# A change to a kernel

A Trainium2 kernel in raw Bass. Each change is traced through the code before it is run; then its result is given, and at the end why.

## The inputs

From the reference program:

~~~python
kernel_name = 'mk_seq_preln_d1_jaxref_r8_7ce3b1'
~~~

The reference program's inputs, by name, type and shape:

~~~text
L0_attn_x: float32 [4, 1024, 128]
L0_attn_Wqkv: float32 [128, 384]
L0_attn_Wout: float32 [128, 128]
L0_ffn_group_centroids: float32 [8, 128]
L0_ffn_expert_centroids: float32 [32, 128]
L0_ffn_bias: float32 [32]
L0_ffn_wg: float32 [32, 128, 256]
L0_ffn_wu: float32 [32, 128, 256]
L0_ffn_wd: float32 [32, 256, 128]
L0_ffn_sg: float32 [128, 256]
L0_ffn_su: float32 [128, 256]
L0_ffn_sd: float32 [256, 128]
~~~

## The kernel

This version passes the check below. Parts that the changes do not touch are left out, as marked.

~~~python
from collections import namedtuple
from contextlib import ExitStack
import concourse.bass as bass
from concourse import mybir
F32 = mybir.dt.float32
F32R = mybir.dt.float32r
BF16 = mybir.dt.bfloat16
U32 = mybir.dt.uint32
ALU = mybir.AluOpType
ACT = mybir.ActivationFunctionType
AX = mybir.AxisListType
P = 128
H, DH, WIN = 16, 8, 64
HALF = DH // 2
STRIP = 64
NS = P // STRIP
NG = H // NS
Q_HI, Q_MID, Q_LO = slice(0, 7, 3), slice(1, 5, 3), slice(2, 3)
K_HI, K_MID, K_LO = slice(0, 3), slice(3, 5), slice(6, 7)
PEN_ROW = 7 * DH
NU = H // 4
NEG = -1e30
NE, NGR, TOPG, TOPK = 32, 8, 4, 4
EPG = NE // NGR
FF = 256
EPS = 1e-5
# ... lines 27 to 29 left out
def constants(N, T):
    import numpy as np
    cap = max(1, int(N / NE * TOPK * 1.25))
# ... lines 33 to 37 left out
    pen = np.zeros((P, N // P), np.float32)
# ... lines 39 to 44 left out
    for part in range(3):
# ... lines 46 to 59 left out
    at, where = 0, {}
# ... lines 61 to 64 left out
def block_kernel(nc, x, w_qkv, w_out, group_c, expert_c, bias, w_g, w_u, w_d, s_g, s_u, s_d, const, out, where, cap):
    BT, T, D = x.shape
    N = BT * T
    NT = N // P
    NSLOT = NE * cap
    ST = cap // P
    SPAN = P + WIN
    ROW = D + 1
    OOB = float(1 << 20)
    QK_SCALE = float(DH) ** -0.5
# ... lines 75 to 82 left out
    with ExitStack() as ctx:
# ... lines 84 to 87 left out
        bank = [ctx.enter_context(nc.psum_tensor(f"bank{i}", [P, 512], F32)) for i in range(8)]
        x_all = sb("x_all", [P, NT, D])
# ... lines 90 to 92 left out
        def field(name):
            at, n = where[name]
# ... lines 95 to 97 left out
        pen = field("pen")
        ident = field("ident")
        numbers = field("numbers")
        pair = field("pair").rearrange("p (t k) -> p t k", k=TOPK)
        wqkv = sb("wqkv", [P, 3 * D])
        wout = sb("wout", [P, D])
        ident_b = sb("ident_b", [P, P], BF16)
        before_b = sb("before_b", [P, P], BF16)
        ones_b = sb("ones_b", [P, P], BF16)
        maskq_b = sb("maskq_b", [P, P], BF16)
        comb_st = sb("comb_st", [P, H, P], BF16)
        comb_mv = sb("comb_mv", [P, 2, P], BF16)
# ... lines 110 to 115 left out
        st1 = sb("st1", [P, 6])
        st2 = sb("st2", [P, 6])
        mv1 = sb("mv1", [P, 2, 2])
        mv2 = sb("mv2", [P, 2, 2])
        pin = sb("pin", [P, 2, 3])
        pout = sb("pout", [P, 2, 3])
        ve = sb("ve", [P, 2])
        xn = sb("xn", [P, 2, D])
        xnT = sb("xnT", [P, 2, P])
        ra = sb("ra", [P, 2 * D])
        rb = sb("rb", [P, 2 * D])
        rr = sb("rr", [P, 2, 2 * D])
        r1 = sb("r1", [P, 2 * D])
        qk = sb("qk", [P, 2, 2, H, 8, DH], BF16)
        qT = sb("qT", [P, 2, NG, P], BF16)
        kT = sb("kT", [P, 2, NG, SPAN], BF16)
        v_cur = sb("v_cur", [P, 2, H, 32])
        v_mix = sb("v_mix", [P, 2, H, 32])
        mx = sb("mx", [P, 2, H])
        nm = sb("nm", [P, H])
        mp = sb("mp", [P, 2, 3, H], BF16)
        pt = sb("pt", [P, 2, NU, 512])
        pvT = sb("pvT", [P, 2, 512])
        rec = sb("rec", [P, H])
        on = sb("on", [P, 2, D])
        oT = sb("oT", [P, 2, P])
        xfe = sb("xfe", [P, 2, TOPK, ROW])
        xfT = sb("xfT", [P, 2, P])
        sc = sb("sc", [P, NGR + NE])
# ... lines 145 to 152 left out
        ei8 = sb("ei8", [P, 8], U32)
        ed4 = sb("ed4", [P, 2, TOPK])
        ex4 = sb("ex4", [P, 2, TOPK])
        exs = sb("exs", [P, 2, 1])
        exr = sb("exr", [P, 1])
        oh = sb("oh", [P, TOPK, NE])
        msel = sb("msel", [P, 2, NE], BF16)
        macc = sb("macc", [P, 2, NE], BF16)
        ohp = sb("ohp", [P, TOPK, NE])
        posk = sb("posk", [P, TOPK])
        keep = sb("keep", [P, TOPK])
        slotf = sb("slotf", [P, TOPK])
# ... lines 165 to 188 left out
        S = namedtuple("Semaphores", names)(*[sem(n) for n in names])
# ... lines 190 to 195 left out
        def wait(eng, s, value):
            if not (isinstance(value, int) and value < 1):
                eng.wait_ge(s, value)
        def hold(eng):
            eng.nop(nofuse=True)
# ... lines 201 to 273 left out
        def _(pool):
# ... lines 275 to 284 left out
            def step(tau, tn, tf, tp, ts, tw, tr):
                if tf is not None:
# ... lines 287 to 290 left out
                    g.tensor_tensor(rr[:, b], ra[:, :], rb[:, :], ALU.add).then_inc(S.rope_r, 1)
                if tr is not None:
                    pool.wait_ge(S.xfT_evac, tr.n + 1)
                    hold(pool)
                    g.tensor_copy(xfT_all[:, bass.ts(tr.n, P)], xfT[:, tr.b]).then_inc(S.xfT_kept, 1)
                if tf is not None:
                    pool.wait_ge(S.split_mid, 2 * tf.n + 2)
                    r = r1[:, :].rearrange("p (w h d) -> p w h d", w=2, h=H)
                    g.tensor_tensor(qk[:, b, 0, :, 2, :], r[:, 0], qk[:, b, 0, :, 4, :], ALU.subtract)\
                     .then_inc(S.split_lo, 1)
                    g.tensor_tensor(qk[:, b, 1, :, 6, :], r[:, 1], qk[:, b, 1, :, 4, :], ALU.subtract)\
                     .then_inc(S.split_lo, 1)
                if tw is not None or tn is not None:
                    lo, hi = (0 if tn is not None else 1), (3 if tw is not None else 1)
                    c = tn.b if tn is not None else tw.b
                    if tn is not None:
                        pool.wait_ge(S.ln1, 3 * tn.n + 3)
                    if tw is not None:
                        pool.wait_ge(S.ln2, 6 * tw.n + 6)
# ... lines 310 to 313 left out
                if tw is not None:
                    wait(pool, dispatched[tw.b], 16 * TOPK * tw.half)
# ... lines 316 to 318 left out
                if tr is not None:
                    if isinstance(tr.n, int) and tr.n == 0:
                        pool.wait_ge(S.filled, 16 * NE)
                    pool.wait_ge(S.slot_ready, tr.n + 1)
                    pool.wait_ge(S.xfe_id, tr.n + 1)
                    pool.wait_ge(S.xf_ready, tr.n + 1)
# ... lines 325 to 331 left out
            pool.wait_ge(S.zeroed, 16 * NT)
            with pool.Fori(0, NE // 2) as i:
                for c in range(2):
# ... lines 335 to 337 left out
                    hold(pool)
                    for j in range(ST):
                        g.indirect_dma_start(
                            out=pairs_d, out_offset=bass.IndirectOffsetOnAxis(ap=yidx[:, c, j:j + 1], axis=0),
                            in_=yout[:, c, j, :], in_offset=None, bounds_check=N * TOPK - 1,
                            oob_is_err=False).then_inc(y_sent[c], 16)
        @block.scalar
        def _(act):
            a = nc.scalar
            act.dma_start(cent[0:NGR, :], group_c).then_inc(S.cent_loaded, 16)
            act.dma_start(cent[NGR:NGR + NE, :], expert_c).then_inc(S.cent_loaded, 16)
            act.dma_start(wqkv[:, :], w_qkv).then_inc(S.w_loaded, 16)
            act.dma_start(wout[:, :], w_out).then_inc(S.w_loaded, 16)
            act.dma_start(bias_b[:, :], bias.rearrange("(o e) -> o e", o=1).broadcast_to([P, NE]))\
               .then_inc(S.w_loaded, 16)
            act.dma_start(sgw[:, :], s_g).then_inc(S.w_loaded, 16)
            act.dma_start(suw[:, :], s_u).then_inc(S.w_loaded, 16)
            act.dma_start(sdw[:, :, :], s_d.rearrange("(c p) n -> p c n", c=2)).then_inc(S.w_loaded, 16)
# ... lines 356 to 377 stand in the diff
                    r = rr[:, b].rearrange("p (w h d) -> p w h d", w=2, h=H)
# ... lines 379 to 389 stand in the diff
                    a.copy(pvT[:, ts.b], bank[7][:, :]).then_inc(S.pv_evac, 1)
                if tf is not None:
                    v = bank[4][:, 2 * D:3 * D].rearrange("p (h d) -> p h d", h=H)
                    act.wait_ge(S.rope_ab, 3 * tf.n + 3)
                    wait(act, S.pv_done, tf.n - 1)
                    wait(act, S.v_prev, tf.n - 1)
                    a.copy(v_cur[:, b, :, 0:DH], v).then_inc(S.v_evac, 1)
                    a.copy(v_mix[WIN:P, b, :, 0:DH], v[0:WIN]).then_inc(S.v_evac, 1)
# ... lines 398 to 408 stand in the diff
                     .then_inc(S.qT_evac, 1)
                    act.wait_ge(S.qkT_done, 2 * tf.n + 2)
                    wait(act, S.k_prev, tf.n - 1)
                    a.copy(kT[:, b, :, WIN:SPAN], bank[6][:, :].bitcast(BF16).rearrange("p (g t) -> p g t", g=NG))\
                     .then_inc(S.kT_evac, 1)
            attention_steps(act, step)
            def shared_step(m, _):
                if m is not None:
                    for h in range(2):
                        act.wait_ge(S.sh_gu, 4 * m.n + (2 * h + 1))
                        wait(act, S.sh_down, m.n - 1)
                        a.activation(sact[:, m.b, h], bank[h][:, :], ACT.Silu).then_inc(S.sh_act, 1)
# ... lines 421 to 440 left out
            with act.Fori(0, NT) as t:
                act.wait_ge(S.comb_step, TOPK * (t + 1))
                act.dma_start(out_v[:, bass.ds(t, 1), :], x_all[:, bass.ds(t, 1), :]).then_inc(S.stored, 16)
            act.wait_ge(S.stored, 16 * NT)
        @block.tensor
        def _(pe):
            mm = nc.tensor.matmul
# ... lines 448 to 453 left out
            def step(tau, tn, tf, tp, ts, tw, tr):
                def first_scores(u):
                    s, g4 = u % NS, u // NS * 4
                    bk = bank[u % 2]
                    wait(pe, S.p1_reduced, NU * tp.n + (u - 1) if not isinstance(tp.n, int) or tp.n else u - 1)
                    if u == 1:
                        wait(pe, S.mT_evac, tp.n)
                    mm(bk[:, :].rearrange("p (c j) -> p c j", c=4), ident_b[:, :],
                       maskq_b[:, :].unsqueeze(1).broadcast_to([P, 4, P]), start=True, stop=False,
                       skip_group_check=True)
                    rows = slice(STRIP * s, STRIP * (s + 1))
                    for hb in range(2):
                        for c in range(4):
                            last = mm(bk[hb * WIN:(hb + 1) * WIN, c * P:(c + 1) * P],
                                      qT[rows, tp.b, g4 + c, hb * WIN:(hb + 1) * WIN],
                                      kT[rows, tp.b, g4 + c, hb * WIN:hb * WIN + P], start=False, stop=(c == 3),
                                      skip_group_check=True)
                    last.then_inc(S.p1_scores, 1)
                def second_scores(u):
                    s, g4 = u % NS, u // NS * 4
                    bk = bank[2 + u % 2]
                    wait(pe, S.exp_done, NU * ts.n + (u - 1) if not isinstance(ts.n, int) or ts.n else u - 1)
                    for c in range(4):
                        mm(bk[:, c * P:(c + 1) * P], comb_st[0:WIN + 3 * H, NS * (g4 + c) + s, :],
                           comb_mv[0:WIN + 3 * H, ts.b, :], start=(c == 0), stop=False, skip_group_check=True)
                    rows = slice(STRIP * s, STRIP * (s + 1))
                    for c in range(4):
                        for hb in range(2):
                            at = c * P + hb * WIN
                            last = mm(bk[:, at:at + WIN], kT[rows, ts.b, g4 + c, hb * WIN:hb * WIN + P],
# ... lines 484 to 495 stand in the diff
                    nc.tensor.transpose(bank[5][:, 0:P], xn[:, tf.b], ident[:, :]).then_inc(S.xnT_done, 1)
                if tp is not None:
                    pe.wait_ge(S.qT_evac, tp.n + 1)
# ... lines 499 to 559 stand in the diff
                    pe.wait_ge(S.p1_reduced, NU * tp.n + NU)
                    pe.wait_ge(S.negm, 4 * tp.n + 4)
                    hold(pe)
# ... lines 563 to 580 stand in the diff
                        for gg in range(NG):
                            last = nc.tensor.transpose(
                                bank[5 + w][:, :].bitcast(BF16)[:, gg * P:(gg + 1) * P],
                                qk[:, tf.b, w, NS * gg:NS * (gg + 1)].rearrange("p h c d -> p (h c d)"),
                                ident_b[:, :])
                        last.then_inc(S.qkT_done, 1)
            attention_steps(pe, step)
            pe.wait_ge(S.mT_evac, NT)
            pe.wait_ge(S.v_evac, 2 * NT)
            pe.wait_ge(S.pos_read, NT)
            pe.wait_ge(S.xfT_kept, NT)
            pe.wait_ge(S.x1_ready, NT)
            def shared_step(m, md):
                if m is not None:
                    for h in range(2):
                        cols = slice(h * P, (h + 1) * P)
                        wait(pe, S.sh_act, 2 * m.n + (h - 1) if not isinstance(m.n, int) or m.n else 0)
                        mm(bank[h][:, :], sgw[:, cols], xfT_all[:, bass.ts(m.n, 512)], start=True, stop=True)\
                          .then_inc(S.sh_gu, 1)
                        wait(pe, S.sh_mul, 2 * m.n + (h - 1) if not isinstance(m.n, int) or m.n else 0)
                        mm(bank[2 + h][:, :], suw[:, cols], xfT_all[:, bass.ts(m.n, 512)], start=True, stop=True)\
                          .then_inc(S.sh_gu, 1)
                if md is not None:
                    pe.wait_ge(S.sh_mul, 2 * md.n + 2)
                    wait(pe, S.sh_added, md.n - 1)
                    for j in range(4):
                        for h in range(2):
                            last = mm(bank[4 + md.b][:, j * D:(j + 1) * D], sact[:, md.b, h, j * P:(j + 1) * P],
                                      sdw[:, h, :], start=(h == 0), stop=(h == 1))
                    last.then_inc(S.sh_down, 1)
            lagged_steps(pe, shared_step, N // 512, False)
            pe.wait_ge(S.sh_added, N // 512)
            def expert_step(en, e, ed):
# ... lines 614 to 624 left out
                if ed is not None:
# ... lines 626 to 628 left out
                    for j in range(ST):
                        for h in range(2):
                            last = mm(bank[6 + j // 4][:, j % 4 * D:(j % 4 + 1) * D],
                                      hact[:, ed.b, h, j * P:(j + 1) * P], wdn[:, ed.b, h, :],
                                      start=(h == 0), stop=(h == 1))
                    last.then_inc(S.down_done, 1)
# ... lines 635 to 646 left out
        def _(dve):
            v = nc.vector
            dve.wait_ge(S.const_loaded, 16)
            casts = [
                v.tensor_copy(ident_b[:, :], ident),
                v.tensor_copy(before_b[:, :], field("before")),
# ... lines 653 to 661 left out
                v.memset(macc[:, 0], 0.0),
                v.tensor_copy(kT[:, 0, :, 0:WIN],
                              pen[:, 0:1].unsqueeze(2).broadcast_to([P, NG, WIN])),
# ... lines 665 to 668 left out
            v.memset(qk[:, :, 0, :, 7, 0:1], 1.0).then_inc(S.casts, 1)
            v.memset(v_cur[:, :, :, DH:DH + 1], 1.0).then_inc(S.casts, 1)
            v.memset(v_mix[:, :, :, DH:DH + 1], 1.0).then_inc(S.casts, 1)
            dve.wait_ge(S.cent_len, 3)
            v.tensor_scalar(cent_sq[:, :], cent[:, :], cent_n[:, 2:3], None, ALU.mult).then_inc(S.cent_unit, 1)
            dve.wait_ge(S.centT_done, 1)
            v.tensor_copy(centT[:, :], bank[0][:, 0:NGR + NE]).then_inc(S.centT_evac, 1)
            dve.wait_ge(S.x_loaded, 16)
            dve.wait_ge(S.w_loaded, 16 * 6)
            def step(tau, tn, tf, tp, ts, tw, tr):
                def maxima(u):
                    m = mx[:, tp.b].rearrange("p (g s) -> p g s", s=NS)
                    s, g4 = u % NS, u // NS * 4
# ... lines 682 to 705 stand in the diff
                    z = bank[4][:, 0:2 * D].rearrange("p (h c i) -> p h c i", c=2, i=HALF)
                    zb = rb[:, :].rearrange("p (h c i) -> p h c i", c=2, i=HALF)
                    ct = cos[:, bass.ds(tf.n, 1), :].broadcast_to([P, 4 * H, HALF])
                    stn = sin[:, bass.ds(tf.n, 1), :].broadcast_to([P, 2 * H, HALF])
# ... lines 710 to 832 stand in the diff
                    wait(dve, S.xfT_done, tw.n - 1)
                    v.tensor_scalar(xfe[:, tw.b, :, 0:D], x_all[:, bass.ds(tw.n, 1), :].broadcast_to([P, TOPK, D]),
# ... lines 835 to 860 stand in the diff
            attention_steps(dve, step)
            def shared_step(m, md):
                if m is not None:
                    for h in range(2):
                        dve.wait_ge(S.sh_act, 2 * m.n + (h + 1))
                        dve.wait_ge(S.sh_gu, 4 * m.n + (2 * h + 2))
                        v.tensor_tensor(sact[:, m.b, h], sact[:, m.b, h], bank[2 + h][:, :], ALU.mult)\
                         .then_inc(S.sh_mul, 1)
                if md is not None:
                    dve.wait_ge(S.sh_down, md.n + 1)
                    xs = x_all[:, bass.ds(4 * md.n, 4), :]
                    v.tensor_tensor(xs, xs, bank[4 + md.b][:, :].rearrange("p (t d) -> p t d", d=D), ALU.add)\
                     .then_inc(S.sh_added, 1)
            lagged_steps(dve, shared_step, N // 512, False)
            def expert_step(en, e, ed):
                def times_up(ch):
                    for h in range(2):
# ... lines 878 to 880 left out
                        v.tensor_tensor(hs, hs, bank[4 + h][:, 0:CH], ALU.mult).then_inc(S.h_mul, 1)
# ... lines 882 to 889 left out
                if en is not None:
                    dve.wait_ge(xg_arrived[en.b], 16 * (en.half + 1))
                    wait(dve, S.yidx_ready, en.n - 1)
                    v.tensor_copy(ypair[:, en.b], xg[:, en.b, :, D]).then_inc(S.ypair_ready, 1)
# ... lines 894 to 897 left out
                    v.tensor_copy(xgT[:, en.b, 4 * P:cap], bank[1][:, 0:cap - 4 * P]).then_inc(S.xgT_evac, 1)
            lagged_steps(dve, expert_step, NE, True)
            dve.wait_ge(S.sh_added, N // 512)
            with dve.Fori(0, NT // 4) as i:
                for c in range(4):
                    t = 4 * i + c
                    xt = x_all[:, bass.ds(t, 1), :].rearrange("p o d -> p (o d)")
                    dve.wait_ge(r_arrived[c], 16 * (i + 1))
                    for k in range(TOPK):
                        if k:
                            dve.wait_ge(S.comb_step, TOPK * t + k)
# ... lines 909 to 913 left out
def kernel(**inputs):
# ... lines 915 to 925 left out
    const, where, cap = constants(shape[0] * shape[1], shape[1])
# ... lines 927 to 932 left out
~~~

## The check

Each version is built for the chip and then run in the instruction-level simulator with its race detector on. The run must end, and the outputs must be finite and agree with the reference within bounds. A version can fail by a data race, a semaphore race, a deadlock, NaN or inf, wrong values, a read of memory that it has not written, or a refusal by the build. The simulator fills memory that was never written with NaN and refuses most reads of bytes that still belong to an earlier tile. The race detector takes semaphore waits and drains, with what follows from them, as order. Queue order serves between TensorE's matmuls and transposes, except in the row-tile case below; on another engine it does not order a compute instruction's write after an earlier compute instruction's read, whatever the distance. It also counts as data races, when nothing orders them, two engines on one PSUM bank and 32-partition quadrant, reads included; two matmuls from different row tiles of one tiling mode into one bank and quadrant; and two Pool instructions in which different Q7 cores both read or both write the same 16 partitions, the cores being counted from each operand's start partition. A wait on an engine's compute instruction covers its earlier compute instructions. Most reads of SBUF or PSUM bytes last written under another tensor's name are refused, padding included.

## Change 1, to the kernel above

~~~diff
--- before.py
+++ after.py
@@ -356,22 +356,21 @@
             act.wait_ge(S.cent_loaded, 32)
             a.activation(cent_sq[:, :], cent[:, :], ACT.Square, accum_out=cent_n[:, 0:1]).then_inc(S.cent_sum, 1)
             def step(tau, tn, tf, tp, ts, tw, tr):
-                if ts is not None:
-                    wait(act, S.pv_done, ts.n - 1)
-                    for u in range(NU):
-                        act.wait_ge(S.p2_scores, NU * ts.n + (u + 1))
-                        a.activation(pt[:, ts.b, u], bank[2 + u % 2][:, :], ACT.Exp, scale=QK_SCALE)\
-                         .then_inc(S.exp_done, 1)
+                if tr is not None:
+                    act.wait_ge(S.xfT_done, tr.n + 1)
+                    wait(act, S.router_done, tr.n - 1)
+                    wait(act, S.xfT_kept, tr.n - 1)
+                    a.copy(xfT[:, tr.b], bank[4][:, 3 * D:3 * D + P]).then_inc(S.xfT_evac, 1)
                 if tf is not None:
                     act.wait_ge(S.xnT_done, tf.n + 1)
                     wait(act, S.qkv_done, tf.n - 1)
                     a.copy(xnT[:, tf.b], bank[5][:, 0:P]).then_inc(S.xnT_evac, 1)
-                    b = tf.b
                 if tw is not None:
                     act.wait_ge(S.oT_done, tw.n + 1)
                     wait(act, S.wout_done, tw.n - 1)
                     a.copy(oT[:, tw.b], bank[3][:, 0:P]).then_inc(S.oT_evac, 1)
                 if tf is not None:
+                    b = tf.b
                     act.wait_ge(S.rope_r, tf.n + 1)
                     wait(act, S.qkT_done, 2 * (tf.n - 1))
                     wait(act, S.split_lo, 2 * (tf.n - 1))
@@ -379,11 +378,16 @@
                     for w, part in enumerate((Q_HI, K_HI)):
                         a.copy(qk[:, b, w, :, part, :], r[:, w].unsqueeze(2).broadcast_to([P, H, 3, DH]))\
                          .then_inc(S.split_hi, 1)
-                if tr is not None:
-                    act.wait_ge(S.xfT_done, tr.n + 1)
-                    wait(act, S.router_done, tr.n - 1)
-                    wait(act, S.xfT_kept, tr.n - 1)
-                    a.copy(xfT[:, tr.b], bank[5][:, 0:P]).then_inc(S.xfT_evac, 1)
+                if ts is not None:
+                    wait(act, S.pv_done, ts.n - 1)
+                    for u in range(NU):
+                        act.wait_ge(S.p2_scores, NU * ts.n + (u + 1))
+                        a.activation(pt[:, ts.b, u], bank[2 + u % 2][:, :], ACT.Exp, scale=QK_SCALE)\
+                         .then_inc(S.exp_done, 1)
+                if tr is not None:
+                    act.wait_ge(S.route, 12 * tr.n + 10)
+                    wait(act, S.gate_done, 2 * (tr.n - 1))
+                    a.activation(ex4[:, tr.b], ed4[:, tr.b], ACT.Exp, accum_out=exs[:, tr.b]).then_inc(S.gate_exp, 1)
                 if ts is not None:
                     act.wait_ge(S.pv_done, ts.n + 1)
                     wait(act, S.pvT_done, ts.n - 1)
@@ -398,11 +402,6 @@
                     if not isinstance(tf.n, int) or tf.n:
                         act.wait_ge(S.v_evac, 2 * tf.n)
                         a.copy(v_mix[0:WIN, b, :, 0:DH], v_cur[WIN:P, 1 - b, :, 0:DH]).then_inc(S.v_prev, 1)
-                if tr is not None:
-                    act.wait_ge(S.route, 12 * tr.n + 10)
-                    wait(act, S.gate_done, 2 * (tr.n - 1))
-                    a.activation(ex4[:, tr.b], ed4[:, tr.b], ACT.Exp, accum_out=exs[:, tr.b]).then_inc(S.gate_exp, 1)
-                if tf is not None:
                     wait(act, S.p2_scores, NU * (tf.n - 1))
                     act.wait_ge(S.qkT_done, 2 * tf.n + 1)
                     a.copy(qT[:, b], bank[5][:, :].bitcast(BF16).rearrange("p (g t) -> p g t", g=NG))\
@@ -484,12 +483,29 @@
                                       qT[rows, ts.b, g4 + c, hb * WIN:(hb + 1) * WIN], start=False,
                                       stop=(c == 3 and hb == 1), skip_group_check=True)
                     last.then_inc(S.p2_scores, 1)
-                if ts is not None:
-                    pe.wait_ge(S.mT_evac, ts.n + 1)
-                    wait(pe, S.onorm, ts.n - 1)
-                    wait(pe, S.x1_ready, ts.n - 1)
-                    for u in range(NU):
-                        second_scores(u)
+                def weighted_values(u):
+                    pe.wait_ge(S.exp_done, NU * ts.n + (u + 1))
+                    for c in range(4):
+                        h = NS * (u // NS * 4 + c) + u % NS
+                        for hb in range(2):
+                            vals = (v_cur if hb else v_mix)[:, ts.b, h, :]
+                            at = c * P + hb * WIN
+                            to = h // 4 * P + hb * WIN
+                            last = mm(bank[7][32 * (h % 4):32 * (h % 4 + 1), to:to + WIN], vals,
+                                      pt[:, ts.b, u, at:at + WIN], start=True, stop=True)
+                    return last
+                if tw is not None:
+                    pe.wait_ge(S.pv_evac, tw.n + 1)
+                    pe.wait_ge(S.exp_done, NU * tw.n + NU)
+                    for q in range(4):
+                        last = nc.tensor.transpose(bank[2][:, q * P:(q + 1) * P], pvT[:, tw.b, q * P:(q + 1) * P],
+                                                   ident[:, :])
+                    last.then_inc(S.pvT_done, 1)
+                if tr is not None:
+                    pe.wait_ge(S.xf_ready, tr.n + 1)
+                    pe.wait_ge(S.v_evac, min(2 * (tr.n + 4), 2 * NT) if isinstance(tr.n, int) else 2 * (tr.n + 4))
+                    nc.tensor.transpose(bank[4][:, 3 * D:3 * D + P], xfe[:, tr.b, 0, 0:D], ident[:, :])\
+                      .then_inc(S.xfT_done, 1)
                 if tf is not None:
                     pe.wait_ge(S.xn_ready, tf.n + 1)
                     wait(pe, S.qT_evac, tf.n)
@@ -499,61 +515,51 @@
                     pe.wait_ge(S.kT_evac, tp.n + 1)
                     wait(pe, S.k_prev, tp.n)
                     first_scores(0)
-                if tw is not None:
-                    pe.wait_ge(S.pv_evac, tw.n + 1)
-                    if ts is not None:
-                        pe.wait_ge(S.exp_done, NU * ts.n + NU - 1)
-                    for q in range(4):
-                        last = nc.tensor.transpose(bank[2][:, q * P:(q + 1) * P], pvT[:, tw.b, q * P:(q + 1) * P],
-                                                   ident[:, :])
-                    last.then_inc(S.pvT_done, 1)
-                if tp is not None:
-                    first_scores(1)
-                if tf is not None:
-                    pe.wait_ge(S.xnT_evac, tf.n + 1)
-                    wait(pe, S.v_evac, 2 * tf.n)
-                    mm(bank[4][:, 0:3 * D], xnT[:, tf.b], wqkv[:, :], start=True, stop=True).then_inc(S.qkv_done, 1)
-                if tp is not None:
-                    first_scores(2)
-                if tw is not None:
-                    pe.wait_ge(S.onorm, tw.n + 1)
-                    if ts is not None:
-                        pe.wait_ge(S.exp_done, NU * ts.n + NU)
-                    nc.tensor.transpose(bank[3][:, 0:P], on[:, tw.b], ident[:, :]).then_inc(S.oT_done, 1)
-                if tp is not None:
-                    first_scores(3)
-                if tr is not None:
-                    pe.wait_ge(S.xf_ready, tr.n + 1)
-                    if tf is not None:
-                        pe.wait_ge(S.xnT_evac, tf.n + 1)
-                    nc.tensor.transpose(bank[5][:, 0:P], xfe[:, tr.b, 0, 0:D], ident[:, :]).then_inc(S.xfT_done, 1)
-                if tw is not None:
-                    pe.wait_ge(S.oT_evac, tw.n + 1)
-                    mm(bank[3][:, P:2 * P], oT[:, tw.b], wout[:, :], start=True, stop=True).then_inc(S.wout_done, 1)
-                if ts is not None:
-                    pe.wait_ge(S.v_evac, 2 * ts.n + 2)
-                    wait(pe, S.v_prev, ts.n)
-                    wait(pe, S.pv_evac, ts.n)
-                    def weighted_values(u):
-                        pe.wait_ge(S.exp_done, NU * ts.n + (u + 1))
-                        for c in range(4):
-                            h = NS * (u // NS * 4 + c) + u % NS
-                            for hb in range(2):
-                                vals = (v_cur if hb else v_mix)[:, ts.b, h, :]
-                                at = c * P + hb * WIN
-                                to = h // 4 * P + hb * WIN
-                                last = mm(bank[7][32 * (h % 4):32 * (h % 4 + 1), to:to + WIN], vals,
-                                          pt[:, ts.b, u, at:at + WIN], start=True, stop=True)
-                        return last
-                    weighted_values(0)
                 if tr is not None:
                     pe.wait_ge(S.xfT_evac, tr.n + 1)
                     pe.wait_ge(S.kT_evac, min(tr.n + 4, NT) if isinstance(tr.n, int) else tr.n + 4)
                     wait(pe, S.pos_read, tr.n)
                     mm(bank[6][:, 0:NGR + NE], xfT[:, tr.b], centT[:, :], start=True, stop=True)\
                       .then_inc(S.router_done, 1)
+                if tf is not None:
+                    pe.wait_ge(S.xnT_evac, tf.n + 1)
+                    wait(pe, S.v_evac, 2 * tf.n)
+                    if tr is not None:
+                        pe.wait_ge(S.xfT_evac, tr.n + 1)
+                    mm(bank[4][:, 0:3 * D], xnT[:, tf.b], wqkv[:, :], start=True, stop=True).then_inc(S.qkv_done, 1)
+                if tp is not None:
+                    first_scores(1)
+                if tw is not None:
+                    pe.wait_ge(S.onorm, tw.n + 1)
+                    nc.tensor.transpose(bank[3][:, 0:P], on[:, tw.b], ident[:, :]).then_inc(S.oT_done, 1)
+                if tp is not None:
+                    first_scores(2)
+                if tw is not None:
+                    pe.wait_ge(S.oT_evac, tw.n + 1)
+                    mm(bank[3][:, P:2 * P], oT[:, tw.b], wout[:, :], start=True, stop=True).then_inc(S.wout_done, 1)
                 if ts is not None:
-                    for u in range(1, NU):
+                    pe.wait_ge(S.mT_evac, ts.n + 1)
+                    wait(pe, S.onorm, ts.n)
+                    second_scores(0)
+                if tp is not None:
+                    first_scores(3)
+                if ts is not None:
+                    wait(pe, S.x1_ready, ts.n)
+                    second_scores(1)
+                    second_scores(2)
+                    second_scores(3)
+                if tr is not None:
+                    pe.wait_ge(S.sel_ready, tr.n + 1)
+                    wait(pe, S.acc_ready, tr.n)
+                    pe.wait_ge(S.sc_ready, tr.n + 1)
+                    mm(bank[6][:, P:P + NE], before_b[:, :], msel[:, tr.b], start=True, stop=False)
+                    mm(bank[6][:, P:P + NE], ones_b[:, :], macc[:, tr.b], start=False, stop=True)\
+                      .then_inc(S.pos_done, 1)
+                if ts is not None:
+                    pe.wait_ge(S.v_evac, 2 * ts.n + 2)
+                    wait(pe, S.v_prev, ts.n)
+                    wait(pe, S.pv_evac, ts.n)
+                    for u in range(NU):
                         last = weighted_values(u)
                     last.then_inc(S.pv_done, 1)
                 if tp is not None:
@@ -563,18 +569,9 @@
                     nc.tensor.transpose(bank[1][:, :].bitcast(BF16)[0:3 * H, 0:P],
                                         mp[:, tp.b].rearrange("p c h -> p (c h)"), ident_b[:, :])\
                       .then_inc(S.mT_done, 1)
-                if tr is not None:
-                    pe.wait_ge(S.sel_ready, tr.n + 1)
-                    wait(pe, S.acc_ready, tr.n)
-                    pe.wait_ge(S.sc_ready, tr.n + 1)
-                    mm(bank[6][:, P:P + NE], before_b[:, :], msel[:, tr.b], start=True, stop=False)
-                    mm(bank[6][:, P:P + NE], ones_b[:, :], macc[:, tr.b], start=False, stop=True)\
-                      .then_inc(S.pos_done, 1)
                 if tf is not None:
                     pe.wait_ge(S.split_hi, 2 * tf.n + 2)
                     pe.wait_ge(S.split_lo, 2 * tf.n + 2)
-                    if tr is not None:
-                        pe.wait_ge(S.xfT_evac, tr.n + 1)
                     for w in range(2):
                         if w and tr is not None:
                             pe.wait_ge(S.pos_read, tr.n + 1)
@@ -682,24 +679,40 @@
                     dve.wait_ge(S.p1_scores, NU * tp.n + (u + 1))
                     v.tensor_reduce(m[:, g4:g4 + 4, s], bank[u % 2][:, :].rearrange("p (c j) -> p c j", c=4),
                                     AX.X, ALU.max).then_inc(S.p1_reduced, 1)
+                R = 12
+                by_group = lambda ap: ap.rearrange("p (g e) -> p g e", g=NGR)
+                row = lambda t: x_all[:, bass.ds(t.n, 1), :].rearrange("p o d -> p (o d)")
                 if tf is not None and (not isinstance(tf.n, int) or tf.n):
                     dve.wait_ge(S.kT_evac, tf.n)
                     wait(dve, S.p2_scores, NU * (tf.n - 1))
                     v.tensor_scalar(kT[:, tf.b, :, 0:WIN], kT[:, 1 - tf.b, :, P:SPAN],
                                     pen[:, bass.ds(tf.n, 1)], None, ALU.add).then_inc(S.k_prev, 1)
-                if tp is not None:
-                    maxima(0)
                 if tw is not None:
                     dve.wait_ge(S.pvT_done, tw.n + 1)
                     wait(dve, S.oT_done, tw.n - 1)
                     wait(dve, S.onorm, tw.n)
                     pv = bank[2][:, :].rearrange("p (h d) -> p h d", h=H)
                     v.reciprocal(rec[:, :], pv[:, :, DH]).then_inc(S.recip, 1)
+                if tn is not None:
+                    v.bn_stats(st1[:, :], row(tn)).then_inc(S.ln1, 1)
+                if tw is not None:
                     dve.wait_ge(S.recip, tw.n + 1)
                     v.tensor_tensor(on[:, tw.b].rearrange("p (h d) -> p h d", h=H), pv[:, :, 0:DH],
                                     rec[:, :].unsqueeze(2).broadcast_to([P, H, DH]), ALU.mult).then_inc(S.onorm, 1)
-                if tp is not None:
-                    maxima(1)
+                if tn is not None:
+                    dve.wait_ge(S.ln1, 3 * tn.n + 1)
+                    hold(dve)
+                    v.bn_aggr(mv1[:, tn.b], st1[:, :]).then_inc(S.ln1, 1)
+                if tp is not None:
+                    maxima(0)
+                if tn is not None:
+                    dve.wait_ge(S.ln1, 3 * tn.n + 2)
+                    v.tensor_scalar(pin[:, tn.b, 0:1], mv1[:, tn.b, 1:2], EPS, None, ALU.add).then_inc(S.ln1, 1)
+                if tr is not None:
+                    n = tr.n
+                    dve.wait_ge(S.router_done, n + 1)
+                    v.tensor_scalar(sc[:, :], bank[6][:, 0:NGR + NE], pout[:, tr.b, 2:3], None, ALU.mult)\
+                     .then_inc(S.sc_ready, 1)
                 if tf is not None:
                     dve.wait_ge(S.qkv_done, tf.n + 1)
                     wait(dve, S.rope_r, tf.n)
@@ -710,123 +723,143 @@
                     v.tensor_tensor(ra[:, :].rearrange("p (m i) -> p m i", i=HALF),
                                     bank[4][:, 0:2 * D].rearrange("p (m i) -> p m i", i=HALF), ct,
                                     ALU.mult).then_inc(S.rope_ab, 1)
-                    v.scalar_tensor_tensor(zb[:, :, 0], z[:, :, 1], -1.0, stn, ALU.mult, ALU.mult)\
-                     .then_inc(S.rope_ab, 1)
-                    v.tensor_tensor(zb[:, :, 1], z[:, :, 0], stn, ALU.mult).then_inc(S.rope_ab, 1)
-                if tp is not None:
-                    maxima(2)
-                    maxima(3)
-                    dve.wait_ge(S.p1_reduced, NU * tp.n + NU)
-                    wait(dve, S.mT_done, tp.n - 1)
-                    v.tensor_scalar(mp[:, tp.b, 0], mx[:, tp.b], -1.0, None, ALU.mult).then_inc(S.negm, 1)
-                    dve.wait_ge(S.negm, 4 * tp.n + 1)
-                    v.scalar_tensor_tensor(nm[:, :], mx[:, tp.b], -1.0, mp[:, tp.b, 0], ALU.mult,
-                                           ALU.subtract).then_inc(S.negm, 1)
-                    dve.wait_ge(S.negm, 4 * tp.n + 2)
-                    v.tensor_copy(mp[:, tp.b, 1], nm[:, :]).then_inc(S.negm, 1)
-                    dve.wait_ge(S.negm, 4 * tp.n + 3)
-                    v.tensor_tensor(mp[:, tp.b, 2], nm[:, :], mp[:, tp.b, 1], ALU.subtract).then_inc(S.negm, 1)
-                if tf is not None:
-                    b = tf.b
-                    dve.wait_ge(S.split_hi, 2 * tf.n + 2)
-                    wait(dve, S.split_lo, 2 * tf.n)
-                    v.tensor_tensor(r1[:, :].rearrange("p (m d) -> p m d", d=DH),
-                                    rr[:, b].rearrange("p (m d) -> p m d", d=DH),
-                                    qk[:, b, :, :, 0, :].rearrange("p w h d -> p (w h) d"), ALU.subtract)\
-                     .then_inc(S.split_rest, 1)
-                    dve.wait_ge(S.split_rest, tf.n + 1)
-                    for w, part in enumerate((Q_MID, K_MID)):
-                        src = r1[:, w * D:(w + 1) * D].rearrange("p (h d) -> p h d", h=H)
-                        v.tensor_copy(qk[:, b, w, :, part, :], src.unsqueeze(2).broadcast_to([P, H, 2, DH]))\
-                         .then_inc(S.split_mid, 1)
-                if tw is not None:
-                    dve.wait_ge(S.wout_done, tw.n + 1)
-                    xt = x_all[:, bass.ds(tw.n, 1), :].rearrange("p o d -> p (o d)")
-                    v.tensor_tensor(xt, xt, bank[3][:, P:2 * P], ALU.add).then_inc(S.x1_ready, 1)
-                if tn is not None:
-                    v.bn_stats(st1[:, :], x_all[:, bass.ds(tn.n, 1), :].rearrange("p o d -> p (o d)"))\
-                     .then_inc(S.ln1, 1)
-                    dve.wait_ge(S.ln1, 3 * tn.n + 1)
-                    hold(dve)
-                    v.bn_aggr(mv1[:, tn.b], st1[:, :]).then_inc(S.ln1, 1)
-                    dve.wait_ge(S.ln1, 3 * tn.n + 2)
-                    v.tensor_scalar(pin[:, tn.b, 0:1], mv1[:, tn.b, 1:2], EPS, None, ALU.add).then_inc(S.ln1, 1)
-                if tw is not None:
-                    dve.wait_ge(S.x1_ready, tw.n + 1)
-                    hold(dve)
-                    v.bn_stats(st2[:, :], x_all[:, bass.ds(tw.n, 1), :].rearrange("p o d -> p (o d)"))\
-                     .then_inc(S.ln2, 1)
-                    dve.wait_ge(S.ln2, 6 * tw.n + 1)
-                    hold(dve)
-                    v.bn_aggr(mv2[:, tw.b], st2[:, :]).then_inc(S.ln2, 1)
-                    c = tw.b
-                    dve.wait_ge(S.ln2, 6 * tw.n + 2)
-                    v.tensor_scalar(pin[:, c, 1:2], mv2[:, tw.b, 1:2], EPS, None, ALU.add).then_inc(S.ln2, 1)
-                    dve.wait_ge(S.ln2, 6 * tw.n + 3)
-                    v.reciprocal(ve[:, 0:1], pin[:, c, 1:2]).then_inc(S.ln2, 1)
-                    dve.wait_ge(S.ln2, 6 * tw.n + 4)
-                    v.tensor_scalar(ve[:, 1:2], ve[:, 0:1], mv2[:, tw.b, 1:2], float(D), ALU.mult, ALU.mult)\
-                     .then_inc(S.ln2, 1)
-                    dve.wait_ge(S.ln2, 6 * tw.n + 5)
-                    v.tensor_scalar(pin[:, c, 2:3], ve[:, 1:2], 1e-24, None, ALU.max).then_inc(S.ln2, 1)
-                if tr is not None:
-                    dve.wait_ge(S.router_done, tr.n + 1)
-                    v.tensor_scalar(sc[:, :], bank[6][:, 0:NGR + NE], pout[:, tr.b, 2:3], None, ALU.mult)\
-                     .then_inc(S.sc_ready, 1)
-                if tr is not None:
-                    n = tr.n
-                    R = 12
+                if tr is not None:
                     dve.wait_ge(S.sc_ready, n + 1)
                     v.tensor_tensor(es[:, :], sc[:, NGR:NGR + NE], bias_b[:, :], ALU.add).then_inc(S.route, 1)
                     v.max(gm8[:, :], sc[:, 0:NGR]).then_inc(S.route, 1)
+                if tf is not None:
+                    v.scalar_tensor_tensor(zb[:, :, 0], z[:, :, 1], -1.0, stn, ALU.mult, ALU.mult)\
+                     .then_inc(S.rope_ab, 1)
+                if tr is not None:
                     dve.wait_ge(S.route, R * n + 2)
                     hold(dve)
                     v.max_index(gi8[:, :], gm8[:, :], sc[:, 0:NGR]).then_inc(S.route, 1)
+                if tf is not None:
+                    v.tensor_tensor(zb[:, :, 1], z[:, :, 0], stn, ALU.mult).then_inc(S.rope_ab, 1)
+                if tr is not None:
                     dve.wait_ge(S.route, R * n + 3)
                     v.tensor_tensor(geq[:, :, :], numbers[:, 0:NGR].unsqueeze(2).broadcast_to([P, NGR, TOPG]),
                                     gi8[:, 0:TOPG].unsqueeze(1).broadcast_to([P, NGR, TOPG]), ALU.is_equal)\
                      .then_inc(S.route, 1)
+                if tp is not None:
+                    maxima(1)
+                if tr is not None:
                     dve.wait_ge(S.route, R * n + 4)
                     v.tensor_reduce(gsel[:, :], geq[:, :, :], AX.X, ALU.add).then_inc(S.route, 1)
+                if tw is not None:
+                    dve.wait_ge(S.wout_done, tw.n + 1)
+                    v.tensor_tensor(row(tw), row(tw), bank[3][:, P:2 * P], ALU.add).then_inc(S.x1_ready, 1)
+                if tr is not None:
                     dve.wait_ge(S.route, R * n + 5)
                     v.tensor_scalar(gpen[:, :], gsel[:, :], 1e9, -1e9, ALU.mult, ALU.add).then_inc(S.route, 1)
-                    by_group = lambda ap: ap.rearrange("p (g e) -> p g e", g=NGR)
                     v.tensor_tensor(by_group(es2[:, :]), by_group(es[:, :]),
                                     gsel[:, :].unsqueeze(2).broadcast_to([P, NGR, EPG]), ALU.mult)\
                      .then_inc(S.route, 1)
+                if tw is not None:
+                    dve.wait_ge(S.x1_ready, tw.n + 1)
+                    hold(dve)
+                    v.bn_stats(st2[:, :], row(tw)).then_inc(S.ln2, 1)
+                if tr is not None:
                     dve.wait_ge(S.route, R * n + 7)
                     v.tensor_tensor(by_group(es[:, :]), by_group(es2[:, :]),
                                     gpen[:, :].unsqueeze(2).broadcast_to([P, NGR, EPG]), ALU.add)\
                      .then_inc(S.route, 1)
+                if tw is not None:
+                    dve.wait_ge(S.ln2, 6 * tw.n + 1)
+                    hold(dve)
+                    v.bn_aggr(mv2[:, tw.b], st2[:, :]).then_inc(S.ln2, 1)
+                if tr is not None:
                     dve.wait_ge(S.route, R * n + 8)
                     hold(dve)
                     v.max(em8[:, :], es[:, :]).then_inc(S.route, 1)
+                if tw is not None:
+                    c = tw.b
+                    dve.wait_ge(S.ln2, 6 * tw.n + 2)
+                    v.tensor_scalar(pin[:, c, 1:2], mv2[:, tw.b, 1:2], EPS, None, ALU.add).then_inc(S.ln2, 1)
+                if tp is not None:
+                    maxima(2)
+                if tr is not None:
                     dve.wait_ge(S.route, R * n + 9)
+                    wait(dve, S.gate_exp, n - 1)
                     hold(dve)
-                    wait(dve, S.gate_exp, n - 1)
                     v.tensor_scalar(ed4[:, tr.b], em8[:, 0:TOPK], em8[:, 0:1], None, ALU.subtract)\
                      .then_inc(S.route, 1)
                     v.max_index(ei8[:, :], em8[:, :], es[:, :]).then_inc(S.route, 1)
+                if tw is not None:
+                    dve.wait_ge(S.ln2, 6 * tw.n + 3)
+                    v.reciprocal(ve[:, 0:1], pin[:, c, 1:2]).then_inc(S.ln2, 1)
+                if tr is not None:
                     dve.wait_ge(S.route, R * n + 11)
                     v.tensor_tensor(oh[:, :, :], numbers.unsqueeze(1).broadcast_to([P, TOPK, NE]),
                                     ei8[:, 0:TOPK].unsqueeze(2).broadcast_to([P, TOPK, NE]), ALU.is_equal)\
                      .then_inc(S.route, 1)
+                if tw is not None:
+                    dve.wait_ge(S.ln2, 6 * tw.n + 4)
+                    v.tensor_scalar(ve[:, 1:2], ve[:, 0:1], mv2[:, tw.b, 1:2], float(D), ALU.mult, ALU.mult)\
+                     .then_inc(S.ln2, 1)
+                if tr is not None:
                     dve.wait_ge(S.route, R * n + 12)
                     wait(dve, S.pos_done, n - 1)
                     with nc.allow_low_precision("marks are 0 or 1"):
                         v.tensor_reduce(msel[:, tr.b], oh[:, :, :].rearrange("p k e -> p e k"), AX.X, ALU.add)\
                          .then_inc(S.sel_ready, 1)
-                if tp is not None:
-                    dve.wait_ge(S.mT_done, tp.n + 1)
-                    wait(dve, S.p2_scores, NU * (tp.n - 1))
-                    v.tensor_copy(comb_mv[WIN:WIN + 3 * H, tp.b, :], bank[1][:, :].bitcast(BF16)[0:3 * H, 0:P])\
-                     .then_inc(S.mT_evac, 1)
+                if tw is not None:
+                    dve.wait_ge(S.ln2, 6 * tw.n + 5)
+                    v.tensor_scalar(pin[:, c, 2:3], ve[:, 1:2], 1e-24, None, ALU.max).then_inc(S.ln2, 1)
+                if tf is not None:
+                    dve.wait_ge(S.split_hi, 2 * tf.n + 2)
+                    wait(dve, S.split_lo, 2 * tf.n)
+                    v.tensor_tensor(r1[:, :].rearrange("p (m d) -> p m d", d=DH),
+                                    rr[:, tf.b].rearrange("p (m d) -> p m d", d=DH),
+                                    qk[:, tf.b, :, :, 0, :].rearrange("p w h d -> p (w h) d"), ALU.subtract)\
+                     .then_inc(S.split_rest, 1)
+                if tp is not None:
+                    maxima(3)
+                mids = enumerate((Q_MID, K_MID))
+                def middle():
+                    w, part = next(mids)
+                    src = r1[:, w * D:(w + 1) * D].rearrange("p (h d) -> p h d", h=H)
+                    v.tensor_copy(qk[:, tf.b, w, :, part, :], src.unsqueeze(2).broadcast_to([P, H, 2, DH]))\
+                     .then_inc(S.split_mid, 1)
+                if tf is not None:
+                    dve.wait_ge(S.split_rest, tf.n + 1)
+                    middle()
+                if tp is not None:
+                    dve.wait_ge(S.p1_reduced, NU * tp.n + NU)
+                    wait(dve, S.mT_done, tp.n - 1)
+                    v.tensor_scalar(mp[:, tp.b, 0], mx[:, tp.b], -1.0, None, ALU.mult).then_inc(S.negm, 1)
+                if tf is not None:
+                    middle()
+                if tp is not None:
+                    dve.wait_ge(S.negm, 4 * tp.n + 1)
+                    v.scalar_tensor_tensor(nm[:, :], mx[:, tp.b], -1.0, mp[:, tp.b, 0], ALU.mult,
+                                           ALU.subtract).then_inc(S.negm, 1)
+                if tr is not None:
+                    dve.wait_ge(S.pos_done, n + 1)
+                    v.tensor_tensor(macc[:, 1 - tr.b], macc[:, tr.b], msel[:, tr.b], ALU.add).then_inc(S.acc_ready, 1)
+                if tp is not None:
+                    dve.wait_ge(S.negm, 4 * tp.n + 2)
+                    v.tensor_copy(mp[:, tp.b, 1], nm[:, :]).then_inc(S.negm, 1)
+                if tr is not None:
+                    v.tensor_tensor(ohp[:, :, :], oh[:, :, :],
+                                    bank[6][:, P:P + NE].unsqueeze(1).broadcast_to([P, TOPK, NE]), ALU.mult)\
+                     .then_inc(S.pos_read, 1)
+                if tp is not None:
+                    dve.wait_ge(S.negm, 4 * tp.n + 3)
+                    v.tensor_tensor(mp[:, tp.b, 2], nm[:, :], mp[:, tp.b, 1], ALU.subtract).then_inc(S.negm, 1)
+                if tr is not None:
+                    dve.wait_ge(S.pos_read, n + 1)
+                    v.tensor_reduce(posk[:, :], ohp[:, :, :], AX.X, ALU.add).then_inc(S.slots, 1)
                 if tn is not None:
                     dve.wait_ge(S.pow_done, tau + 2)
                     wait(dve, S.xnT_done, tn.n - 1)
-                    v.tensor_scalar(xn[:, tn.b], x_all[:, bass.ds(tn.n, 1), :].rearrange("p o d -> p (o d)"),
-                                    mv1[:, tn.b, 0:1], pout[:, tn.b, 0:1], ALU.subtract, ALU.mult)\
-                     .then_inc(S.xn_ready, 1)
+                    v.tensor_scalar(xn[:, tn.b], row(tn), mv1[:, tn.b, 0:1], pout[:, tn.b, 0:1], ALU.subtract,
+                                    ALU.mult).then_inc(S.xn_ready, 1)
+                if tr is not None:
+                    dve.wait_ge(S.slots, 4 * n + 1)
+                    v.tensor_scalar(keep[:, :], posk[:, :], float(cap), None, ALU.is_lt).then_inc(S.slots, 1)
+                    v.scalar_tensor_tensor(slotf[:, :], ei8[:, 0:TOPK], float(cap), posk[:, :], ALU.mult,
+                                           ALU.add).then_inc(S.slots, 1)
                 if tw is not None:
                     dve.wait_ge(S.pow_done, tau + 2)
                     wait(dve, dispatched[tw.b], 16 * TOPK * tw.half)
@@ -835,26 +868,20 @@
                                     mv2[:, tw.b, 0:1], pout[:, tw.b, 1:2], ALU.subtract, ALU.mult)\
                      .then_inc(S.xf_ready, 1)
                 if tr is not None:
-                    n = tr.n
-                    dve.wait_ge(S.pos_done, n + 1)
-                    v.tensor_tensor(macc[:, 1 - tr.b], macc[:, tr.b], msel[:, tr.b], ALU.add).then_inc(S.acc_ready, 1)
-                    v.tensor_tensor(ohp[:, :, :], oh[:, :, :],
-                                    bank[6][:, P:P + NE].unsqueeze(1).broadcast_to([P, TOPK, NE]), ALU.mult)\
-                     .then_inc(S.pos_read, 1)
-                    dve.wait_ge(S.pos_read, n + 1)
-                    v.tensor_reduce(posk[:, :], ohp[:, :, :], AX.X, ALU.add).then_inc(S.slots, 1)
-                    dve.wait_ge(S.slots, 4 * n + 1)
-                    v.tensor_scalar(keep[:, :], posk[:, :], float(cap), None, ALU.is_lt).then_inc(S.slots, 1)
-                    v.scalar_tensor_tensor(slotf[:, :], ei8[:, 0:TOPK], float(cap), posk[:, :], ALU.mult,
-                                           ALU.add).then_inc(S.slots, 1)
                     dve.wait_ge(S.slots, 4 * n + 3)
                     v.scalar_tensor_tensor(slotf2[:, :], keep[:, :], -OOB, slotf[:, :], ALU.mult, ALU.add)\
                      .then_inc(S.slots, 1)
+                    dve.wait_ge(S.gate_exp, n + 1)
+                    v.reciprocal(exr[:, :], exs[:, tr.b]).then_inc(S.gate_done, 1)
+                if tp is not None:
+                    dve.wait_ge(S.mT_done, tp.n + 1)
+                    wait(dve, S.p2_scores, NU * (tp.n - 1))
+                    v.tensor_copy(comb_mv[WIN:WIN + 3 * H, tp.b, :], bank[1][:, :].bitcast(BF16)[0:3 * H, 0:P])\
+                     .then_inc(S.mT_evac, 1)
+                if tr is not None:
                     dve.wait_ge(S.slots, 4 * n + 4)
                     wait(dve, dispatched[tr.b], 16 * TOPK * tr.half)
                     v.tensor_scalar(sidx[:, tr.b], slotf2[:, :], OOB, None, ALU.add).then_inc(S.slot_ready, 1)
-                    dve.wait_ge(S.gate_exp, n + 1)
-                    v.reciprocal(exr[:, :], exs[:, tr.b]).then_inc(S.gate_done, 1)
                     dve.wait_ge(S.gate_done, 2 * n + 1)
                     v.scalar_tensor_tensor(gates[:, bass.ds(n, 1), :].rearrange("p o k -> p (o k)"), ex4[:, tr.b],
                                            exr[:, :], keep[:, :], ALU.mult, ALU.mult).then_inc(S.gate_done, 1)
~~~

### Trace

1. The diff, in order.
 - ACT: `xfT` copy goes first and reads `bank[4][:, 3*D:3*D+P]` instead of bank 5. The Exp block of `ts` moves after `split_hi`, and the gate Exp moves up. The `qT` copy joins the preceding `tf` block.
 - PE, top: `second_scores` no longer comes first. The `pvT` transposes (bank 2) lead, waiting `exp_done` at `NU*tw.n+NU`. The `xfT` transpose goes to bank 4 with a new `v_evac` wait.
 - PE, middle: router (bank 6) moves up, then QKV with an added `xfT_evac` wait. `first_scores(1..3)` interleave with `oT`, `wout` and `second_scores`, with `onorm` and `x1_ready` now awaited at `ts.n`. The position matmuls precede `weighted_values`.
 - PE, tail: the `xfT_evac` wait before the `qkT` transposes goes.
 - DVE: routing, norm, rope, maxima and split work is interleaved. `mT_evac` moves near the end.

2. Stage distances. PE awaits `kT_evac, tp.n + 1` before this step's `qkT`, so `tp` lies at least one tile behind `tf`. `mT_evac, ts.n + 1` stands before this step's `mT`, so `ts` is behind `tp`. `pv_evac, tw.n + 1` stands before this step's `weighted_values`, and `xf_ready, tr.n + 1` before the work that leads to it. The router's `kT_evac` wait of `tr.n + 4`, also in the old code, protects bank 6 against the previous step's `kT` copy, so it equals `tf.n`. Four strict gaps totalling four make each gap one. At step tau: tf = tau, tp = tau-1, ts = tau-2, tw = tau-3, tr = tau-4. The double buffering agrees: `tn.b` and `tw.b` share `pin[:, c]`.

3. ACT hunks. Does `b = tf.b` precede its uses? It is set in the `split_hi` block, before the `v_cur`, `v_mix` and `qT` copies. The `qT` wait sits at the outer indentation of the `tf` block, so it also runs for tile 0. Names close.

4. Bank 4 shared by QKV (columns 0:384) and `xfT` (384:512). For tr.n = 0, tf.n = 4, `v_evac` at 8 covers tiles 0 to 3. ACT copies `v` only after `rope_ab` at `3*tf.n+3`, so DVE's rope reads are also finished. QKV then awaits `xfT_evac, tr.n + 1`. PE and ACT never meet in the bank; 512 fp32 columns are exactly one 2 KiB bank, as the Trainium skill's page on PSUM states.

5. Banks 2 and 3. `pvT` in bank 2 follows `exp_done` of all four passes of tile tw. `second_scores(0)` awaits `onorm` at `ts.n`, that is tile tw's DVE read of bank 2. `second_scores(1)` awaits `x1_ready` at `ts.n`, tile tw's read of bank 3. As data hazards these are ordered. They do make PE's second scores depend on DVE work of the same step, which raises the question of whether DVE depends on them earlier in its own stream.

6. DVE's first block, whose text is kept:
 `dve.wait_ge(S.kT_evac, tf.n)` and `wait(dve, S.p2_scores, NU * (tf.n - 1))`, before `v.tensor_scalar(kT[:, tf.b, :, 0:WIN], ...)`.
 NU = 16 // 4 = 4. `p2_scores` rises by one per `second_scores` pass, so `4*(tf.n - 1)` means tiles 0 to tf.n-2 are scored. Since ts.n = tf.n - 2, this is the current step's `ts` tile, all four passes. That is the correct hazard: `kT[:, tf.b]` is the buffer that `ts` reads. In the old PE order `second_scores` ran at the start of the step, so the wait was soon met.

7. By hand, in the new order.
 - tau = 0: tf.n = 0, the block is skipped.
 - tau = 1: tf.n = 1, the threshold is 0 and `wait` emits nothing.
 - tau = 2: tf.n = 2, tp.n = 1, ts.n = 0, no tw or tr. DVE stops on `p2_scores >= 4`, which starts at 0.
 PE at tau = 2: `xnT` needs `xn_ready >= 3`, given in step 1. `first_scores(0)` needs `kT_evac >= 2`, `k_prev >= 1` and `p1_reduced >= 3`, all given in step 1. QKV needs `xnT_evac >= 3` and `v_evac >= 4`, which ACT supplies. `first_scores(1)` needs `p1_reduced >= 4` and `mT_evac >= 1`, present. `first_scores(2)` needs `p1_reduced >= 4*1 + 1 = 5`.
 The fifth increment is `maxima(0)` of tile 1, which stands on DVE after the blocked `k_prev` block. `second_scores(0)` comes after `first_scores(2)` in PE's stream.

8. Can another path raise either count? `p1_reduced` is incremented only in `maxima` on DVE, `p2_scores` only in `second_scores` on PE. ACT at tau = 2 copies `xnT`, then awaits `rope_r`, which needs DVE's `rope_ab`, also behind the block. Pool waits likewise. Nothing breaks the ring: DVE awaits PE's `second_scores(3)`, and PE awaits DVE's `maxima(0)`. The step exists, since the code divides N into 512-row groups and NT is at least 4.

9. A middle trip closes the same way: with tw present, `second_scores(0)` awaits `onorm` at ts.n, and `second_scores(1)` `x1_ready` at ts.n, both issued on DVE after the same blocked wait. The ring is not special to tau = 2.

10. Remaining DVE places, briefly. The route counts still run 1 to 12, with `ed4` tenth, matching `12 * tr.n + 10`. `slots` reaches 4 per tile. `sc` reads `pout[:, tr.b, 2:3]`, which DVE ordered by `pow_done` in the preceding step. `middle()` draws Q then K, and `hold` still precedes the instructions that had it, `ed4` included. These add no earlier fault.

11. Weighing. The bank 4 move is closed by `v_evac` and `xfT_evac`. The cycle of steps 6 to 8 is certain on every schedule and arrives at the fourth step, before routing starts. The forecast is a run that stops with DVE on `p2_scores` and PE on `p1_reduced`.

Verdict before the run: it deadlocks (chance of passing: 3 in 100).

### Result

The version deadlocked.

~~~text
DeadlockException: Deadlock detected!
simulate(): machine quiescent with 42 timeline(s) still parked — deadlock:
  core 0 I-1530: parked on SemWait { wait: SyncWait { sync_type: semaphore, id: 134, ant_name: Some("p1_reduced"), wait_mode: sem_ge_imm, wait_value: Some(5), wait_reg: None }, receive_overhead_ns: 29 }
  core 0 I-1548: parked on Devic
~~~

## Trying a fix

Steps 6 to 8 found it: `p1_reduced` at 5 is PE's wait in `first_scores(2)` of tile 1; the second timeline is cut off. The `k_prev` block must follow `maxima(1)`, rope and `x1_ready`, yet precede the next step; the place after `maxima(3)` meets this without reordering PE.

~~~diff
--- before.py
+++ after.py
@@ -683,9 +683,4 @@
                 by_group = lambda ap: ap.rearrange("p (g e) -> p g e", g=NGR)
                 row = lambda t: x_all[:, bass.ds(t.n, 1), :].rearrange("p o d -> p (o d)")
-                if tf is not None and (not isinstance(tf.n, int) or tf.n):
-                    dve.wait_ge(S.kT_evac, tf.n)
-                    wait(dve, S.p2_scores, NU * (tf.n - 1))
-                    v.tensor_scalar(kT[:, tf.b, :, 0:WIN], kT[:, 1 - tf.b, :, P:SPAN],
-                                    pen[:, bass.ds(tf.n, 1)], None, ALU.add).then_inc(S.k_prev, 1)
                 if tw is not None:
                     dve.wait_ge(S.pvT_done, tw.n + 1)
@@ -816,4 +811,9 @@
                 if tp is not None:
                     maxima(3)
+                if tf is not None and (not isinstance(tf.n, int) or tf.n):
+                    dve.wait_ge(S.kT_evac, tf.n)
+                    wait(dve, S.p2_scores, NU * (tf.n - 1))
+                    v.tensor_scalar(kT[:, tf.b, :, 0:WIN], kT[:, 1 - tf.b, :, P:SPAN],
+                                    pen[:, bass.ds(tf.n, 1)], None, ALU.add).then_inc(S.k_prev, 1)
                 mids = enumerate((Q_MID, K_MID))
                 def middle():
~~~

At the new place DVE has already issued everything that `second_scores(3)` needs: `onorm`, `x1_ready`, two maxima, and the rope work that lets ACT reach its Exp block. Both users of `k_prev`, `first_scores(0)` and the `kT` copy, ask only for the previous step's count. No count changes. The remaining risk is a race or a second ring that the early stop hid, perhaps in left-out Pool lines. Chance of passing: 87 in 100.

The patched version passed the check.

The run confirms that the moved block breaks the ring and that no second ring or race shows in the simulator; the patched version was not run on a chip. The patch cures the fault: both waits stay and only their place changes. It gives up the early `k_prev`, and the `middle()` copies still follow the wait on `p2_scores`. By the printed waits it would serve behind the `mT_evac` block too, but that place was not run, and some of the Pool's lines are left out. The bank 4 move was not tested alone.

## Why change 1 failed

The rule comes from the code: a wait for work of the same step may stand only behind everything on its own engine that this work needs. Before the change the block stood just as early, but `second_scores` led PE's step and asked for nothing that DVE issues behind the block. A chip would hang as well: the Trainium skill's page on debugging hangs lists unsatisfiable semaphore waits as a cause.

The trace in hindsight. The verdict was right, and steps 6 to 8 decided it: they fix both thresholds and find no other source for either count. Step 2 inferred the stage distances from waits because `attention_steps` is left out, and step 8 leaned on unprinted loop bounds and Pool waits. The deadlock bears out that tile 1 is reached in `tp` with DVE stopped. The bank 4 move and the rest of the DVE interleaving, cleared in steps 4 and 10, are not touched by the repair, and the patched version that carries them passed.

To carry over. When a change moves a producer later in one engine's stream, find every wait on its semaphore, evaluate it for the same step, and check that nothing the moved producer now follows or waits for needs, directly or through a third engine, work placed after that wait on the waiting engine.
